# A change to a kernel

A Trainium2 kernel in raw Bass. Each change is traced through the code before it is run; then its result is given, and at the end why.

## The inputs

From the reference program:

~~~python
kernel_name = 'mk_perceiver_d1_seqx_r8_58e566'
~~~

The reference program's inputs, by name, type and shape:

~~~text
x: float32 [32, 64, 256]
ctx_2048: float32 [32, 1601, 256]
L0_xattn_wq: float32 [256, 256]
L0_xattn_bq: float32 [256]
L0_xattn_wkv: float32 [512, 256]
L0_xattn_bkv: float32 [512]
L0_xattn_wp: float32 [256, 256]
L0_xattn_bp: float32 [256]
L0_attn_x_proj_w: float32 [160, 256]
L0_attn_dt_proj_w: float32 [256, 128]
L0_attn_dt_proj_b: float32 [256]
L0_attn_A_log: float32 [256, 16]
L0_attn_D_param: float32 [256]
L0_ffn_gate_w: float32 [64, 256]
L0_ffn_w_gate: float32 [64, 96, 256]
L0_ffn_w_up: float32 [64, 96, 256]
L0_ffn_w_down: float32 [64, 256, 96]
~~~

## The kernel

This version passes the check below. Parts that the changes do not touch are left out, as marked.

~~~python
from contextlib import ExitStack
import numpy as np
import concourse.bass as bass
from concourse import mybir
F32 = mybir.dt.float32
F32R = mybir.dt.float32r
BF16 = mybir.dt.bfloat16
U32 = mybir.dt.uint32
ALU = mybir.AluOpType
ACT = mybir.ActivationFunctionType
AX = mybir.AxisListType
P = 128
B, N, D = 32, 64, 256
M = 1601
H, DH = 16, 16
DT = D // P
TOK = B * N
PAIRS = TOK // P
HG = 8
STRIPS = 4
MP = 1602
KT = (M + P - 1) // P
CHUNKS = [(c, min(512, M - c)) for c in range(0, M, 512)]
CHUNKS_FIRST, CHUNKS_LAST = (0, 1), (2, 3)
NS, R = 16, 128
E, TOPK, FF = 64, 8, 96
CAP = 2 * TOK * TOPK // E
CT = CAP // P
MAGIC = 12582912.0
EPS = 1e-5
STEPS = 4
SLOTS = STEPS * STRIPS
PV_SPLIT = [0, 4, 7, 10, 13]
V_UNITS = [[t for t in (2 * u, 2 * u + 1) if t < KT] for u in range((KT + 1) // 2)]
V_OF_STEP = {0: [4, 5, 6], 1: [0, 1, 2, 3], 2: [4, 5, 6], 3: [0, 1, 2, 3]}
TURNED_BY = [(t - first) % 2 for first, end in zip(PV_SPLIT, PV_SPLIT[1:]) for t in range(first, end)]
def a_order():
    order = []
# ... lines 39 to 66 stand in the diff
    return at
b_at, dve_at, act_at, pool_at = (in_order(o) for o in (B_ORDER, DVE_ORDER, ACT_ORDER, POOL_ORDER))
def up_at(i, j, t):
    e = TURNED_BY[t]
    per = TURNED_BY.count(e)
    return e, (i * STEPS + j) * per + TURNED_BY[:t + 1].count(e)
def two_before(i, j, t):
    return (i, j, t - 2) if t >= 2 else (i, j - 1, KT - 2 + t) if j else (i - 1, STEPS - 1, KT - 2 + t)
def keys_in(t):
    return min(P, M - t * P)
def after(eng, sem, value):
    if isinstance(value, int) and value <= 0:
        return
    eng.wait_ge(sem, value)
class Chain:
    def __init__(self, eng, sem, turn, per, pause=None):
        self.eng, self.sem, self.base, self.per, self.n, self.pause = eng, sem, turn * per, per, 0, pause
    def __call__(self, ins):
        self.n += 1
        ins.then_inc(self.sem, 1)
        self.eng.wait_ge(self.sem, self.base + self.n)
    def carried(self, ins=None):
        if ins is not None:
            self(ins)
        self.n += 1
        self.eng.memset(self.pause, 0.0).then_inc(self.sem, 1)
    def end(self):
        assert self.n == self.per, self.n
def over_pairs(eng, body):
    body(0, True, False, True)
    body(1, True, True, True)
    with eng.Fori(2, PAIRS - 1) as i:
        body(i, True, True, True)
    body(PAIRS - 1, True, True, False)
    body(PAIRS, False, True, False)
def pieces(i, slot, cur, prev, nxt):
    j, s = divmod(slot, STRIPS)
    old = (i - 1, 3) if j == 0 else (i, j - 1)
    tiles = list(range(PV_SPLIT[s], PV_SPLIT[s + 1])) if (prev if j == 0 else cur) else []
    k = v = None
    if cur and (j < 3 or nxt):
        k = (i, j + 1, s) if j < 3 else (i + 1, 0, s)
        if s < len(V_OF_STEP[j]):
            v = {0: (i, 0), 1: (i, 1), 2: (i, 1), 3: (i + 1, 0)}[j] + (V_OF_STEP[j][s],)
    return j, s, old, tiles, k, v
def left_over(i, slot, cur, prev, nxt):
    if slot == 0:
        return None, ((i, 0, V_OF_STEP[3][3]) if cur else None)
    j, s, old, tiles, k, v = pieces(i, slot - 1, cur, prev, nxt)
    return (None, v) if s == 3 else (k, None)
def mixer_phase(nc, io, dram):
    with ExitStack() as ctx:
        def sb(name, shape, dt=F32):
            return ctx.enter_context(nc.sbuf_tensor("sb_" + name, shape, dt))
        def sem(name):
            return ctx.enter_context(nc.semaphore(name))
        wqT = sb("wqT", [P, DT, D])
        wpT = sb("wpT", [P, DT, D])
        wkvT = sb("wkvT", [P, DT, 2 * D])
        xpT = sb("xpT", [P, DT, R + 2 * NS])
        dpT = sb("dpT", [P, D])
        gateT = sb("gateT", [P, DT, E])
        cols = sb("cols", [P, 4, DT])
        bv_row = sb("bv_row", [P, D])
        bp_row = sb("bp_row", [P, D])
        A = sb("A", [P, DT, NS])
        ident = sb("ident", [P, P])
        headmask = sb("headmask", [P, HG])
        before = sb("before", [P, P], BF16)
        ones = sb("ones", [P, P], BF16)
        iota_e = sb("iota_e", [P, E])
        tokid = sb("tokid", [P, 1])
        tile_rows = sb("tile_rows", [P, 1])
        pause, pause_q, pause_p = (sb(n, [P, 1]) for n in ("pause", "pause_q", "pause_p"))
        neg_half = sb("neg_half", [P, 1])
        ctxT = [sb(f"ctxT{n}", [P, DT, M]) for n in range(2)]
        K_hi = [sb(f"K_hi{n}", [P, MP], F32R) for n in range(2)]
        K_lo = [sb(f"K_lo{n}", [P, MP], F32R) for n in range(2)]
        V = [sb(f"V{n}", [P, KT, D]) for n in range(2)]
        Q_hi = [sb(f"Q_hi{n}", [P, HG, N], F32R) for n in range(2)]
# ... lines 147 to 195 left out
        O = ctx.enter_context(nc.psum_tensor("O", [P, 512], F32))
# ... lines 197 to 246 left out
        def _(sp):
# ... lines 248 to 256 left out
            def body(i, cur, prev, nxt):
                if cur and nxt:
# ... lines 259 to 269 left out
                if cur and nxt:
# ... lines 271 to 277 left out
            sp.wait_ge(x3_out, 32 * PAIRS)
        @block.gpsimd
        def _(pool):
# ... lines 281 to 327 left out
            def body(i, cur, prev, nxt):
                if cur:
                    spread_q(i, 1)
                if cur and nxt:
# ... lines 332 to 342 left out
                if cur and nxt:
# ... lines 344 to 357 left out
            pool.wait_ge(scattered, 16 * TOPK * PAIRS)
        @block.tensor
        def _(pe):
# ... lines 361 to 375 left out
            def turn_x(i):
                take(0, a_at(i, "XQ"))
                pe.wait_ge(lnq_up, i + 1)
                for k in range(DT):
                    ins = pe.transpose(W[:, k * P:(k + 1) * P], lnq[:, k * P:(k + 1) * P], ident[:])
                ins.then_inc(bank_full[0], 1)
            def q_mm(i):
                take(0, a_at(i, "Q"))
                pe.wait_ge(bank_free[0], a_at(i, "XQ"))
                for g in range(2):
                    for k in range(DT):
                        ins = pe.matmul(W[:, g * P:(g + 1) * P], wqT[:, k, g * P:(g + 1) * P], xqT[:, k, :],
                                        start=(k == 0), stop=(k == DT - 1))
                ins.then_inc(bank_full[0], 1)
# ... lines 390 to 398 left out
            def v_mm(i, b, unit):
                take(0, a_at(i, "V", b, unit))
# ... lines 401 to 412 left out
                for c in chunks:
                    c0, cn = CHUNKS[c][0], min(512, MP - CHUNKS[c][0])
                    for n, (lhs, rhs) in enumerate(((Q_hi, K_hi), (Q_hi, K_lo), (Q_lo, K_hi))):
                        ins = pe.matmul(S[:, c0:c0 + cn], lhs[j % 2][:, 2 * s:2 * s + 2, :].rearrange("p h n -> p (h n)"),
                                        rhs[j % 2][:, c0:c0 + cn], start=(n == 0), stop=(n == 2))
                if chunks[-1] == len(CHUNKS) - 1:
                    ins.then_inc(s_done, 1)
            def turn(i, j, t):
                n = KT * j + t
                pe.wait_ge(exp_done, i * SLOTS + STRIPS * (j + 1))
                e, count = up_at(*two_before(i, j, t))
                after(pe, t_up[e], count)
                for s in range(STRIPS):
                    ins = pe.transpose(PT[n % 2][0:keys_in(t), s * P:(s + 1) * P],
                                       probs[j % 2][s][:, t * P:t * P + keys_in(t)], ident[:])
                ins.then_inc(t_done, 1)
            def times_v(i, j, t):
                n = KT * j + t
                b, g = divmod(j, 2)
                e, count = up_at(i, j, t)
                pe.wait_ge(t_up[e], count)
                if t == 0:
                    after(pe, o_up, i * STEPS + j)
                    pe.wait_ge(bank_free[0], a_at(i, "V", b, 6))
                for s in range(STRIPS):
                    ins = pe.matmul(O[32 * s:32 * s + 32, 0:P],
                                    V[b][0:keys_in(t), t, g * P + 32 * s:g * P + 32 * s + 32],
                                    probsT[n % 2][0:keys_in(t), s * P:(s + 1) * P],
                                    start=(t == 0), stop=(t == KT - 1))
                ins.then_inc(pv_done, 1)
            def turn_o(i, j):
                part, value = (0, a_at(i, "O", j)) if j < 2 else (1, b_at(i, f"O{j}"))
                take(part, value)
                pe.wait_ge(o_up, i * STEPS + j + 1)
                pe.transpose(W[:, 0:P], OT[:], ident[:]).then_inc(bank_full[part], 1)
            def turn_two(i, name, src, ready, value):
                take(1, b_at(i, name))
                pe.wait_ge(ready, value)
                for k in range(DT):
                    ins = pe.transpose(W[:, k * P:(k + 1) * P], src(k), ident[:])
                ins.then_inc(bank_full[1], 1)
            def rest(i, slot, middle):
                at = (slot, middle)
                if at == (5, False):
                    turn_two(i, "oqT", lambda k: oq[:, k * P:(k + 1) * P], dve_up, dve_at(i, "OQ"))
                if at == (5, True):
                    take(1, b_at(i, "proj"))
                    pe.wait_ge(bank_free[1], b_at(i, "oqT"))
                    for k in range(DT):
                        ins = pe.matmul(W[:, 0:D], oqT[:, k, :], wpT[:, k, :], start=(k == 0), stop=(k == DT - 1))
                    ins.then_inc(bank_full[1], 1)
                if at == (6, False):
                    turn_two(i, "ln2T", lambda k: ln2[:, k * P:(k + 1) * P], dve_up, dve_at(i, "LN2"))
                if at == (6, True):
                    take(1, b_at(i, "xp"))
                    pe.wait_ge(bank_free[1], b_at(i, "ln2T"))
                    for k in range(DT):
                        pe.matmul(W[:, 0:P], xpT[:, k, 0:R], ln2T[:, k, :], start=(k == 0), stop=(k == DT - 1))
                    for k in range(DT):
                        ins = pe.matmul(W[0:2 * NS, P:2 * P], xpT[:, k, R:R + 2 * NS], ln2T[:, k, :],
                                        start=(k == 0), stop=(k == DT - 1))
                    ins.then_inc(bank_full[1], 1)
                if at == (7, False):
                    take(1, b_at(i, "dt"))
                    pe.wait_ge(bank_free[1], b_at(i, "xp"))
                    for h in range(DT):
                        ins = pe.matmul(W[:, h * P:(h + 1) * P], dpT[:, h * P:(h + 1) * P], dlT[:], start=True, stop=True)
                    ins.then_inc(bank_full[1], 1)
                if at == (13, True):
                    turn_two(i, "yT", lambda k: y[:, k, :], dve_up, dve_at(i, "Y1"))
                if at == (14, False):
                    turn_two(i, "ln3T", lambda k: ln3[:, k * P:(k + 1) * P], dve_up, dve_at(i, "LN3"))
                if at == (14, True):
                    take(1, b_at(i, "logits"))
                    pe.wait_ge(bank_free[1], b_at(i, "ln3T"))
                    for k in range(DT):
                        ins = pe.matmul(W[:, 0:E], ln3T[:, k, :], gateT[:, k, :], start=(k == 0), stop=(k == DT - 1))
                    ins.then_inc(bank_full[1], 1)
                if at == (15, False):
                    take(1, b_at(i, "pos"))
# ... lines 493 to 515 stand in the diff
                last[0] = (bank_free[0], a_at(i, "V", 0, 3)) if cur else (bank_free[1], b_at(i - 2, "pos"))
                for slot in range(SLOTS):
                    j, s, old, tiles, k, v = pieces(i, slot, cur, prev, nxt)
                    if cur:
# ... lines 520 to 528 stand in the diff
                    if cur:
                        scores(i, j, s, CHUNKS_LAST)
                    for t in tiles[:2]:
                        turn(*old, t)
                    if k and s == 3:
                        k_mm(*k)
                    if v and s < 3:
                        v_mm(*v)
                    for n, t in enumerate(tiles[:2]):
                        times_v(*old, t)
                        if tiles[n + 2:n + 3]:
                            turn(*old, tiles[n + 2])
                        if n == 0:
                            middle(i, slot, cur, prev, nxt)
                    if not tiles:
                        middle(i, slot, cur, prev, nxt)
                    if k and s < 3:
                        k_mm(*k)
                    if v and s == 3:
                        v_mm(*v)
                    for t in tiles[2:]:
                        times_v(*old, t)
            over_pairs(pe, body)
        @block.scalar
        def _(act):
            act.preload_act_table_set("natural_log_exp_and_others")
            act.wait_ge(w_in, 16 * len(loads))
            act.activation(A[:], A[:], ACT.Exp).then_inc(a_set, 1)
            act.wait_ge(a_set, 1)
            act.mul(A[:], A[:], -1.0).then_inc(a_set, 1)
            act.wait_ge(a_set, 2)
            def k_up(i, j, c):
                g = j % 2
                c0, cn = CHUNKS[c]
                act.wait_ge(bank_full[0], a_at(i, "K", j, c))
                after(act, s_done, i * SLOTS + STRIPS * (j - 1))
                act.activation(K_hi[j % 2][:, c0:c0 + cn], W[:, 0:cn], ACT.Identity,
                               bias=cols[:, BK, g:g + 1]).then_inc(k_hi_up, 1)
            def turned(i, j, t):
                n = KT * j + t
                act.wait_ge(t_done, i * STEPS * KT + n + 1)
                after(act, pv_done, i * STEPS * KT + n - 1)
                act.activation(probsT[n % 2][0:keys_in(t), :], PT[n % 2][0:keys_in(t), :], ACT.Copy).then_inc(t_up[0], 1)
            def soft(i, j, s):
                q = STRIPS * j + s
                act.wait_ge(max_done, i * SLOTS + q + 1)
                after(act, t_done, i * STEPS * KT + KT * (j - 1))
                act.activation(probs[j % 2][s][:], S[:, 0:M], ACT.Exp, bias=negmax[:, q:q + 1],
                               accum_out=den[:, q:q + 1]).then_inc(exp_done, 1)
            def o_up_(i, j):
                act.wait_ge(pv_done, i * STEPS * KT + KT * (j + 1))
                if j == 0:
                    after(act, bank_full[1], b_at(i - 1, "O3"))
                elif j == 3:
                    act.wait_ge(bank_full[1], b_at(i, "O2"))
                else:
                    act.wait_ge(bank_full[0], a_at(i, "O", j - 1))
                act.activation(OT[:], O[:, 0:P], ACT.Copy).then_inc(o_up, 1)
            def rest(i, slot):
                if slot == 7:
                    act.wait_ge(dve_up, dve_at(i, "EZ"))
                    act.activation(lz, ez1, ACT.Ln).then_inc(act_up, 1)
                for h, half, used in {8: [(0, 0, "U"), (0, 1, "U")], 9: [(1, 0, "S00")],
                                      10: [(1, 1, "S01")]}.get(slot, []):
                    act.wait_ge(dve_up, dve_at(i, used))
                    for n in range(NS // 2):
                        m = half * (NS // 2) + n
                        ins = act.activation(abar[half][:, n, :], dt_[:, h, :], ACT.Exp, scale=A[:, h, m:m + 1])
                    ins.then_inc(act_up, 1)
            for c in range(4):
                k_up(0, 0, c)
            def body(i, cur, prev, nxt):
                for slot in range(SLOTS):
                    j, s, old, tiles, k, v = pieces(i, slot, cur, prev, nxt)
                    last_k, _ = left_over(i, slot, cur, prev, nxt)
                    if last_k:
                        k_up(*last_k)
                    if slot % 4 == 0 and (prev if slot < 8 else cur):
                        o_up_(*((i - 1, 2), (i - 1, 3), (i, 0), (i, 1))[j])
                    for t in tiles[:1]:
# ... lines 609 to 626 left out
        def _(dve):
# ... lines 628 to 658 left out
            def x_up(i):
                dve.wait_ge(bank_full[0], a_at(i, "XQ"))
                dve.tensor_copy(xqT[:].rearrange("p k t -> p (k t)"), W[:, 0:D]).then_inc(bank_free[0], 1)
            def split_q(i):
                link = Chain(dve, dve_q2, i, 2)
                dve.wait_ge(bank_full[0], a_at(i, "Q"))
                after(dve, q_up, i * 2 * STEPS)
                link(dve.tensor_scalar(q_f[:, 0, :], W[:, 0:P], cols[:, BQ, 0:1], DH ** -0.5, ALU.add, ALU.mult))
                dve.tensor_scalar(q_f[:, 1, :], W[:, P:2 * P], cols[:, BQ, 1:2], DH ** -0.5, ALU.add, ALU.mult)\
                   .then_inc(bank_free[0], 1)
                dve.wait_ge(bank_free[0], a_at(i, "Q"))
                link(dve.tensor_copy(q_hi[:].bitcast(F32R), q_f[:]))
                dve.tensor_tensor(q_lo[:], q_f[:], q_hi[:], ALU.subtract).then_inc(q_split, 1)
                link.end()
# ... lines 673 to 679 left out
            def v_up(i, b, unit):
                tiles = V_UNITS[unit]
                dve.wait_ge(bank_full[0], a_at(i, "V", b, unit))
                after(dve, pv_done, (i - 1) * STEPS * KT + 2 * KT * (b + 1))
                dve.tensor_copy(V[b][0:keys_in(tiles[-1]), tiles[0]:tiles[-1] + 1, :].rearrange("p t d -> p (t d)"),
# ... lines 685 to 694 left out
            def norm_o(i, j):
                b, g = divmod(j, 2)
                link = Chain(dve, dve_o, i * STEPS + j, 1)
                part, value = (0, a_at(i, "O", j)) if j < 2 else (1, b_at(i, f"O{j}"))
                rd = rden[:, STRIPS * j:STRIPS * (j + 1)]
                dve.wait_ge(exp_done, i * SLOTS + STRIPS * (j + 1))
                link(dve.reciprocal(rd, den[:, STRIPS * j:STRIPS * (j + 1)]))
                dve.wait_ge(bank_full[part], value)
                for h in range(2):
                    rows = slice(h * N, (h + 1) * N)
                    ins = dve.tensor_tensor(
                        o_tok[b * N:(b + 1) * N, g * P:(g + 1) * P].rearrange("n (s h d) -> n s h d", h=2, d=DH)[:, :, h, :],
                        W[rows, 0:P].rearrange("n (s h d) -> n s h d", h=2, d=DH)[:, :, h, :],
                        rd[rows, :].unsqueeze(2).to_broadcast([N, STRIPS, DH]), ALU.mult)
                ins.then_inc(bank_free[part], 1)
                link.end()
# ... lines 711 to 713 left out
            def empty(i, slot, middle, link):
                at = (slot, middle)
                if at == (5, False):
                    copy_out(i, "oqT", oqT[:].rearrange("p k t -> p (k t)"), W[:, 0:D])
                if at == (5, True):
                    dve.wait_ge(xr_in, 16 * (i + 1))
                    link(dve.tensor_tensor(x_res[:], x_res[:], bp_row[:], ALU.add))
                    dve.wait_ge(bank_full[1], b_at(i, "proj"))
                    dve.tensor_tensor(x2[:], W[:, 0:D], x_res[:], ALU.add).then_inc(bank_free[1], 1)
                if at == (6, False):
                    copy_out(i, "ln2T", ln2T[:].rearrange("p k t -> p (k t)"), W[:, 0:D])
                if at == (6, True):
                    after(dve, bc_out, 16 * i)
                    dve.wait_ge(bank_full[1], b_at(i, "xp"))
                    link(dve.tensor_copy(dlT[:], W[:, 0:P]))
                    dve.tensor_copy(BCT[:], W[0:2 * NS, P:2 * P]).then_inc(bank_free[1], 1)
                if at == (7, False):
                    dve.wait_ge(bank_full[1], b_at(i, "dt"))
                    link(dve.tensor_scalar(z[:, 0, :], W[:, 0:P], cols[:, DTB, 0:1], None, ALU.add))
                    dve.tensor_scalar(z[:, 1, :], W[:, P:2 * P], cols[:, DTB, 1:2], None, ALU.add).then_inc(bank_free[1], 1)
                if at == (13, True):
                    after(dve, x3_out, 32 * i)
                    dve.wait_ge(bank_full[1], b_at(i, "yT"))
                    dve.tensor_tensor(x3[:], W[:, 0:D], x2[:], ALU.add).then_inc(bank_free[1], 1)
                if at == (14, False):
                    copy_out(i, "ln3T", ln3T[:].rearrange("p k t -> p (k t)"), W[:, 0:D])
                if at == (14, True):
                    dve.wait_ge(bank_full[1], b_at(i, "logits"))
                    dve.tensor_reduce(st[:, 24:25], W[:, 0:E], AX.X, ALU.max, negate=True).then_inc(dve_up, 1)
                if at == (15, False):
                    dve.wait_ge(bank_full[1], b_at(i, "pos"))
                    link(dve.tensor_tensor(slotv[:], W[:, 0:E], base_e[:], ALU.add))
                    dve.tensor_tensor(base_e[:], W[:, E:2 * E], base_e[:], ALU.add).then_inc(bank_free[1], 1)
            def states(half):
                return slice(half * (NS // 2), (half + 1) * (NS // 2))
            def scan(i, h, half, link):
                dve.wait_ge(act_up, act_at(i, f"AB{h}{half}"))
                link(dve.memset(abar[half].rearrange("p n (b t) -> p n b t", b=2)[:, :, :, 0:1], 0.0))
                dve.wait_ge(pool_up, pool_at(i, f"BX{h}"))
                flat = bx[:, states(half), :].rearrange("p n t -> p (n t)")
                dve.tensor_tensor_scan(flat, abar[half].rearrange("p n t -> p (n t)"), flat, 0.0,
                                       ALU.mult, ALU.add).then_inc(dve_up, 1)
            def times_c(i, h, half, link):
                dve.wait_ge(dve_up, dve_at(i, f"S{h}{half}"))
                mine = bx[:, states(half), :]
                link(dve.tensor_tensor(mine, mine, BC[:, NS:2 * NS, :][:, states(half), :], ALU.mult))
            def sum_states(i, h, half, link):
                part = (y, oqT)[half][:, h, :]
                mine = bx[:, states(half), :]
                link(dve.tensor_reduce(part, mine.rearrange("p n t -> p t n"), AX.X, ALU.add))
                if half == 0:
                    dve.scalar_tensor_tensor(part, ln2T[:, h, :], cols[:, DP, h:h + 1], part, ALU.mult, ALU.add)\
                       .then_inc(dve_y, 1)
                else:
                    dve.wait_ge(dve_y, i * DT + h + 1)
                    dve.tensor_tensor(y[:, h, :], y[:, h, :], part, ALU.add).then_inc(dve_up, 1)
            def rest(i, slot, link):
                def up(ins):
                    ins.then_inc(dve_up, 1)
                if slot == 4:
                    dve.wait_ge(bank_free[1], b_at(i, "O3"))
                    link(dve.tensor_tensor(oq[:], o_tok[:], bv_row[:], ALU.add))
                    up(quantise(link, oq[:], oq[:], 4))
                if slot == 5:
                    dve.wait_ge(bank_free[1], b_at(i, "proj"))
                    up(dve.bn_stats(st[:, 40:46], x2[:]))
                    dve.wait_ge(dve_up, dve_at(i, "X2"))
                    link.carried()
                    link(dve.bn_aggr(st[:, 46:48], st[:, 40:46]))
                    up(dve.tensor_scalar(st[:, 8:9], st[:, 47:48], EPS, None, ALU.add))
                    dve.wait_ge(pool_up, pool_at(i, "R2"))
                    up(dve.tensor_scalar(ln2[:], x2[:], st[:, 46:47], st[:, 9:10], ALU.subtract, ALU.mult))
                if slot == 7:
                    dve.wait_ge(act_up, act_at(i, "EXPZ"))
                    up(dve.tensor_scalar(ez1, ez, 1.0, None, ALU.add))
                    dve.wait_ge(dve_up, dve_at(i, "EZ"))
                    link(dve.scalar_tensor_tensor(negz, ez1, 1.0, ez, ALU.subtract, ALU.subtract))
                    dve.wait_ge(act_up, act_at(i, "LNZ"))
                    link(dve.tensor_tensor(negz, lz, negz, ALU.subtract))
                    link(dve.scalar_tensor_tensor(dt_[:], z[:], 0.0, negz, ALU.max, ALU.add))
                    up(dve.tensor_tensor(u[:], dt_[:], ln2T[:], ALU.mult))
# ... lines 795 to 802 stand in the diff
                    up(moments(link, x3[:], 16, 48))
                    dve.wait_ge(pool_up, pool_at(i, "R3"))
                    up(dve.tensor_scalar(ln3[:], x3[:], st[:, 54:55], st[:, 17:18], ALU.subtract, ALU.mult))
                if slot == 14:
                    dve.wait_ge(bank_free[1], b_at(i, "logits"))
                    link(dve.reciprocal(st[:, 26:27], st[:, 25:26]))
                    link.carried(dve.tensor_scalar(pr[:], pr[:], st[:, 26:27], None, ALU.mult))
                    link.carried(dve.max(top[:], pr[:]))
                    link.carried(dve.max_index(topi[:], top[:], pr[:]))
                    link(dve.match_replace(pr2[:], top[:], pr[:], -1.0))
                    up(dve.tensor_scalar(sel[:], pr2[:], 0.0, None, ALU.is_lt))
                if slot == 15:
                    idx, slot_, pos, ok, low, out_ = (topf[:, n, :] for n in range(6))
                    link(dve.tensor_copy(idx, topi[:]))
                    for t in range(TOPK):
                        ins = dve.scalar_tensor_tensor(junk[:, t], iota_e[:], idx[:, t:t + 1], slotv[:], ALU.is_equal,
                                                       ALU.mult, accum_out=slot_[:, t:t + 1])
                    link(ins)
                    link(dve.scalar_tensor_tensor(pos, idx, -float(CAP), slot_, ALU.mult, ALU.add))
                    link(dve.tensor_scalar(ok, pos, float(CAP), None, ALU.is_lt))
                    link(dve.tensor_tensor(scores_all[:, bass.ds(i * TOPK, TOPK)], top[:], ok, ALU.mult))
                    link(dve.tensor_scalar(low, pos, float(CAP - 1), None, ALU.min))
                    link(dve.scalar_tensor_tensor(low, idx, float(CAP), low, ALU.mult, ALU.add))
                    link(dve.tensor_copy(slots_all[:, bass.ds(i * TOPK, TOPK)], low))
                    link(dve.tensor_scalar(out_, ok, -float(2 * E * CAP), float(2 * E * CAP), ALU.mult, ALU.add))
                    link(dve.tensor_tensor(out_, out_, slot_, ALU.add))
# ... lines 829 to 841 stand in the diff
                for slot in range(SLOTS):
                    j, s, old, tiles, k, v = pieces(i, slot, cur, prev, nxt)
                    last_k, last_v = left_over(i, slot, cur, prev, nxt)
                    if last_k:
                        k_low(*last_k)
                    if last_v:
                        v_up(*last_v)
                    if slot == 13 and prev:
# ... lines 850 to 858 stand in the diff
                    if cur:
                        strip_max(i, j, s)
                    for t in tiles[1:2]:
                        turned(*old, t)
                    if slot == 7 and prev:
                        dve.wait_ge(bank_free[1], b_at(i - 1, "dt"))
                        dve.scalar_tensor_tensor(negz, z[:], -1.0, z[:], ALU.mult, ALU.min).then_inc(dve_up, 1)
                    if k and s == 3:
                        k_low(*k)
                    if v and s < 3:
                        v_up(*v)
                    if slot == 8 and cur:
# ... lines 871 to 885 stand in the diff
            over_pairs(dve, body)
def expert_phase(nc, io, dram):
    with ExitStack() as ctx:
        def sb(name, shape, dt=F32):
            return ctx.enter_context(nc.sbuf_tensor("sb_" + name, shape, dt))
        def sem(name):
            return ctx.enter_context(nc.semaphore(name))
        ident = sb("ident2", [P, P])
        pause = sb("pause2", [P, 1])
        table = sb("table_sb", [E, CAP])
        idx_all = sb("idx_all", [P, E * CT], U32)
        idx = [sb(f"idx{n}", [P, CT], U32) for n in range(2)]
        xg = [[sb(f"xg{n}_{c}", [P, D]) for c in range(CT)] for n in range(2)]
        xT = [sb(f"xT{n}", [P, DT, CAP]) for n in range(2)]
        wgu = [sb(f"wgu{n}", [P, DT, 2 * FF]) for n in range(2)]
        wd = [sb(f"wd{n}", [FF, D]) for n in range(2)]
        sg = sb("sg", [FF, CAP])
        hid = [sb(f"hid{n}", [FF, CAP]) for n in range(2)]
        ys = [sb(f"ys{n}", [P, CT, D]) for n in range(2)]
        XT = [ctx.enter_context(nc.psum_tensor(f"XT{k}", [P, CAP], F32)) for k in range(DT)]
        G = ctx.enter_context(nc.psum_tensor("G", [P, CAP], F32))
        U = ctx.enter_context(nc.psum_tensor("U", [P, CAP], F32))
        Y = [ctx.enter_context(nc.psum_tensor(f"Y{k}", [P, 2, D], F32)) for k in range(2)]
        e_const = sem("e_const")
        tab_in = sem("tab_in")
        tab_t = sem("tab_t")
        tab_up = sem("tab_up")
        w_in = [sem(f"ew_in{n}") for n in range(2)]
        idx_up = sem("idx_up")
        x_in = [sem(f"ex_in{n}") for n in range(2)]
        xt_done = sem("xt_done")
        xt_up = [sem("xt_up_act"), sem("xt_up_dve")]
        gu_done = sem("gu_done")
        sg_up = sem("sg_up")
        hid_up = sem("hid_up")
        y_done = sem("y_done")
        y_up = [sem("y_up_act"), sem("y_up_dve")]
        y_out = [sem(f"y_out{n}") for n in range(2)]
        block = ctx.enter_context(nc.Block())
        def over_experts(eng, body):
            for e in range(2):
                body(e, e)
            with eng.Fori(1, E // 2 - 1) as two:
                for n in range(2):
                    body(2 * two + n, n)
            for e in range(E - 2, E):
                body(e, e % 2)
        def x_count(e, n):
            return (e - n) * (16 * CT // 2) + 16 * CT
        def w_count(e, n):
            return (e - n) * 16 + 32
        @block.sync
        def _(sp):
            sp.dma_start(table[:], dram["table"].rearrange("(e c) o -> e (c o)", e=E)).then_inc(tab_in, 16)
            def body(e, n):
                after(sp, gu_done, e - 1)
                sp.dma_start(wgu[n][:], io["wgu"][bass.ds(e, 1)].rearrange("o (k p) f -> p (o k) f", p=P)).then_inc(w_in[n], 16)
                after(sp, y_done, e - 1)
                sp.dma_start(wd[n][:], io["wdT"][bass.ds(e, 1)].rearrange("o f d -> (o f) d")).then_inc(w_in[n], 16)
                if isinstance(e, int) and e == 0:
                    return
                store(e - 1, 1 - n)
            def store(e, n):
                for m in range(2):
                    sp.wait_ge(y_up[m], e + 1)
                sp.dma_start(dram["y"][bass.ds(e * CAP, CAP), :].rearrange("(c p) d -> p c d", p=P), ys[n][:]).then_inc(y_out[n], 16)
            over_experts(sp, body)
            store(E - 1, (E - 1) % 2)
            for n in range(2):
                sp.wait_ge(y_out[n], 16 * (E // 2))
        @block.gpsimd
        def _(pool):
            pool.memset(ident[:], 0.0).then_inc(e_const, 1)
            pool.wait_ge(e_const, 1)
            pool.affine_select(out=ident[:], in_=ident[:], compare_op=ALU.not_equal, fill=1.0, base=0,
                               pattern=[[-1, P]], channel_multiplier=1).then_inc(e_const, 1)
            pool.wait_ge(tab_up, 1)
            def body(e, n):
                if not (isinstance(e, int) and e < 2):
                    pool.wait_ge(x_in[n], x_count(e, n) - 16 * CT)
# ... lines 966 to 975 left out
        def _(pe):
# ... lines 977 to 990 left out
            def body(e, n):
# ... lines 992 to 1000 left out
                if not (isinstance(e, int) and e == E - 1):
# ... lines 1002 to 1010 left out
        def _(act):
            def body(e, n):
                if n == 0 and isinstance(e, int) and e == 0:
# ... lines 1014 to 1016 left out
                if not (isinstance(e, int) and e == E - 1):
                    turned(e + 1, 1 - n)
                act.wait_ge(y_done, e + 1)
                if not (isinstance(e, int) and e < 2):
# ... lines 1021 to 1028 left out
        def _(dve):
# ... lines 1030 to 1036 left out
            def body(e, n):
                if n == 0 and isinstance(e, int) and e == 0:
# ... lines 1039 to 1043 left out
                if not (isinstance(e, int) and e == E - 1):
                    turned(e + 1, 1 - n)
                dve.wait_ge(y_done, e + 1)
                if not (isinstance(e, int) and e < 2):
# ... lines 1048 to 1050 left out
def combine_phase(nc, io, dram, out):
    with ExitStack() as ctx:
        def sb(name, shape, dt=F32):
            return ctx.enter_context(nc.sbuf_tensor("sb_" + name, shape, dt))
        def sem(name):
            return ctx.enter_context(nc.semaphore(name))
# ... lines 1057 to 1070 left out
        def over_tiles(eng, body):
            for i in range(2):
                body(i, i)
            with eng.Fori(1, PAIRS // 2) as two:
# ... lines 1075 to 1077 left out
        def _(sp):
            def load(i, n):
                if not (isinstance(i, int) and i < 2):
# ... lines 1081 to 1087 left out
            for n in range(2):
                sp.wait_ge(o_out[n], 16 * (PAIRS // 2))
        @block.gpsimd
        def _(pool):
            pool.memset(zeros[:], 0.0).then_inc(zero_up, 1)
            pool.wait_ge(zero_up, 1)
            def body(i, n):
                if not (isinstance(i, int) and i < 2):
# ... lines 1096 to 1117 left out
def perceiver(nc, ins, out):
    with ExitStack() as ctx:
        dram = {
# ... lines 1121 to 1125 left out
            "slots_sb": ctx.enter_context(nc.sbuf_tensor("slots_all", [P, PAIRS * TOPK], U32)),
            "scores_sb": ctx.enter_context(nc.sbuf_tensor("scores_all", [P, PAIRS * TOPK], F32)),
# ... lines 1128 to 1162 left out
~~~

## The check

Each version is built for the chip and then run in the instruction-level simulator with its race detector on. The run must end, and the outputs must be finite and agree with the reference within bounds. A version can fail by a data race, a semaphore race, a deadlock, NaN or inf, wrong values, a read of memory that it has not written, or a refusal by the build. The simulator fills memory that was never written with NaN and refuses most reads of bytes that still belong to an earlier tile.

## Change 1, to the kernel above

~~~diff
--- before.py
+++ after.py
@@ -39,28 +39,28 @@
     for slot in range(SLOTS):
         j, s = divmod(slot, STRIPS)
         if slot == 12:
-            order.append(("O", 1))
-        if slot == 13:
             order.append(("Q",))
         k = [("K", (j + 1) % STEPS, s)]
         v = [("V", 1 if j in (1, 2) else 0, V_OF_STEP[j][s])] if s < len(V_OF_STEP[j]) else []
         order += k if s == 3 else v
-        if slot == 8:
-            order.append(("O", 0))
-        if slot == 12:
-            order.append(("XQ",))
+        order += {8: [("O", 0)], 11: [("XQ",)], 12: [("O", 1)]}.get(slot, [])
         order += v if s == 3 else k
     return order
 A_ORDER = a_order()
 assert A_ORDER.index(("V", 0, 6)) < A_ORDER.index(("K", 1, 3)) and A_ORDER.index(("V", 1, 6)) < A_ORDER.index(("K", 3, 3))
-AHEAD = A_ORDER[A_ORDER.index(("V", 0, 0)):]
+AHEAD = [use for use in A_ORDER[A_ORDER.index(("XQ",)):] if use[0] != "O"]
 B_ORDER = ["O2", "O3", "oqT", "proj", "ln2T", "xp", "dt", "yT", "ln3T", "logits", "pos"]
 DVE_ORDER = ["OQ", "X2", "V2", "LN2", "Z", "EZ", "U", "S00", "S01", "Y0", "S10", "S11", "Y1", "V3", "LN3", "LOGITS", "SEL", "ROUTE"]
 ACT_ORDER = ["EXPZ", "LNZ", "AB00", "AB01", "AB10", "AB11"]
 POOL_ORDER = ["R2", "BX0", "BX1", "R3"]
 B_LINKS = 48
 def a_at(i, *name):
-    return len(AHEAD) + (i - (name in AHEAD)) * len(A_ORDER) + A_ORDER.index(name) + 1
+    if isinstance(i, int) and i == 0 and name in AHEAD:
+        return AHEAD.index(name) + 1
+    at = len(AHEAD) + (i - (name in AHEAD)) * len(A_ORDER) + A_ORDER.index(name) + 1
+    if isinstance(i, int) and i == PAIRS - 1:
+        at -= sum(use in AHEAD for use in A_ORDER[:A_ORDER.index(name)]) * (name not in AHEAD)
+    return at
 def in_order(order):
     def at(i, name):
         return i * len(order) + order.index(name) + 1
@@ -493,23 +493,23 @@
                     pe.wait_ge(dve_up, dve_at(i, "SEL"))
                     pe.matmul(W[:, 0:E], before[:], sel[:], start=True, stop=True)
                     pe.matmul(W[:, E:2 * E], ones[:], sel[:], start=True, stop=True).then_inc(bank_full[1], 1)
+            turn_x(0)
+            q_mm(0)
             for c in range(STRIPS):
-                if c == 1:
-                    q_mm(0)
                 first, second = (v_mm, (0, 0, V_OF_STEP[3][c])), (k_mm, (0, 0, c))
                 if c == 3:
                     first, second = second, first
                 first[0](*first[1])
-                if c == 0:
-                    turn_x(0)
                 second[0](*second[1])
             def middle(i, slot, cur, prev, nxt):
                 if slot == 8 and cur:
                     turn_o(i, 0)
                 if slot == 4 and prev:
                     turn_o(i - 1, 3)
-                if slot == 12 and cur and nxt:
+                if slot == 11 and cur and nxt:
                     turn_x(i + 1)
+                if slot == 12 and cur:
+                    turn_o(i, 1)
                 if prev:
                     rest(i - 1, slot, True)
             def body(i, cur, prev, nxt):
@@ -520,9 +520,7 @@
                         scores(i, j, s, CHUNKS_FIRST)
                     if slot == 1 and prev:
                         turn_o(i - 1, 2)
-                    if slot == 12 and cur:
-                        turn_o(i, 1)
-                    if slot == 13 and cur and nxt:
+                    if slot == 12 and cur and nxt:
                         q_mm(i + 1)
                     if prev:
                         rest(i - 1, slot, False)
@@ -795,8 +793,8 @@
                 for step, h, half in {8: [(scan, 0, 0), (times_c, 0, 0)],
                                       9: [(sum_states, 0, 0), (scan, 0, 1)],
                                       10: [(times_c, 0, 1), (sum_states, 0, 1)],
-                                      11: [(scan, 1, 0), (times_c, 1, 0)],
-                                      12: [(sum_states, 1, 0), (scan, 1, 1), (times_c, 1, 1)]}.get(slot, []):
+                                      11: [(scan, 1, 0), (times_c, 1, 0), (sum_states, 1, 0)],
+                                      12: [(scan, 1, 1), (times_c, 1, 1)]}.get(slot, []):
                     step(i, h, half, link)
                 if slot == 13:
                     dve.wait_ge(bank_free[1], b_at(i, "yT"))
@@ -829,13 +827,11 @@
                     after(dve, scattered, 16 * TOPK * i)
                     up(dve.tensor_copy(sc_idx[:], out_))
             norm_q(0)
+            x_up(0)
+            split_q(0)
             for c in range(STRIPS):
-                if c == 1:
-                    split_q(0)
                 if c < 3:
                     v_up(0, 0, V_OF_STEP[3][c])
-                if c == 0:
-                    x_up(0)
                 k_low(0, 0, c)
             def body(i, cur, prev, nxt):
                 link = Chain(dve, dve_b, i - 1, B_LINKS, pause[:])
@@ -850,9 +846,7 @@
                         sum_states(i - 1, 1, 1, link)
                     if slot == 1 and prev:
                         norm_o(i - 1, 2)
-                    if slot == 12 and cur:
-                        norm_o(i, 1)
-                    if slot == 13 and cur and nxt:
+                    if slot == 12 and cur and nxt:
                         split_q(i + 1)
                     if prev:
                         empty(i - 1, slot, False, link)
@@ -871,15 +865,17 @@
                         norm_o(i, 0)
                     if slot == 4 and prev:
                         norm_o(i - 1, 3)
-                    if slot == 12 and cur and nxt:
+                    if slot == 11 and cur and nxt:
                         x_up(i + 1)
+                    if slot == 12 and cur:
+                        norm_o(i, 1)
                     if prev:
                         empty(i - 1, slot, True, link)
                     for t in tiles[3:4]:
                         turned(*old, t)
                     if prev:
                         rest(i - 1, slot, link)
-                    if slot == 3 and cur and nxt:
+                    if slot == 2 and cur and nxt:
                         norm_q(i + 1)
                 if prev:
                     link.end()
~~~

### Trace

1. Hunks in order.
 - `a_order`: Q moves to the head of slot 12, XQ to slot 11, O1 to the middle of slot 12. `AHEAD` now starts at XQ and drops "O". `a_at` gains cases for i = 0 and i = PAIRS-1. These are counts on `bank_full[0]`/`bank_free[0]`, which guard PSUM tensor W.
 - PE prologue: `turn_x(0)` and `q_mm(0)` come first. `middle`: `turn_x(i+1)` at 11, `turn_o(i,1)` at 12.
 - PE body: `q_mm(i+1)` at 12; the old `turn_o(i,1)` is gone from there.
 - DVE `rest`: `sum_states(1,0)` moves from slot 12 to 11 (bx, y, dve_b, dve_y).
 - DVE prologue: `x_up(0)`, `split_q(0)` come first.
 - DVE body: `split_q` at 12, `x_up` at 11, `norm_o(i,1)` in the middle of 12, `norm_q(i+1)` at slot 2 (was 3).

2. The new list, from index 0: V04 K10 V05 K11 V06 K12 K13 V10 K20 V11 K21 V12 K22 K23 V13 V14 O0(16) K30 V15 K31 V16 K32 K33(22) XQ(23) Q(24) V00(25) O1(26) K00(27) V01 K01 V02 K02 K03(32) V03(33). The length is 34. Both asserted orders hold: 4 < 6 and 20 < 22. AHEAD is XQ Q V00 K00 V01 K01 V02 K02 K03 V03, so 10 entries.

3. Do the counts match the uses? For i = 0, XQ..V03 give 1..10. V04 of pair 0 is 10+0+0+1 = 11. O1 of pair 0 is 37. XQ of pair 1 is 10+0+23+1 = 34, which is 10 prologue uses plus the 24th of body 0. V03 of pair 1 is 44, and V04 of pair 1 is 10+34+1 = 45. In a middle trip, i = 5, O1 is 10+170+27 = 207, between V00 of pair 6 (206) and K00 of pair 6 (208). The counts are consecutive.

4. Last pair, i = 15: no AHEAD use is issued in that body (`nxt` false makes k and v None for j = 3, and turn_x/q_mm are guarded). O1 is then the 24th A use: 10+510+24. The formula gives 10+510+27 minus the AHEAD entries before index 26 (XQ, Q, V00 = 3), which is equal. Names before index 23 subtract nothing. `last[0]` uses V03 of pair 15, an AHEAD name with no subtraction: 10+14·34+34 = 520, the true total then. In body 16, `o_up_(15,2)` waits for `a_at(15,"O",1)` with the integer 15, so it gets the corrected value. Fori covers 2..14, so i there never equals 15; i+1 = 15 appears only with AHEAD names. The counts close.

5. Does PE issue in that order? Slot 11 (s = 3): `k_mm` K33, then `middle` XQ, no v. Slot 12 (s = 0): `q_mm` before scores LAST, `v_mm` V00, `times_v` t0, `middle` O1, `k_mm` K00. This matches. No B use lies in slots 11 or 12 (`rest` has 5, 6, 7, 13, 14, 15). The prologue gives XQ, Q, V00, K00, V01, K01, V02, K02, K03, V03, with c = 3 swapped, as in AHEAD.

6. Does DVE drain in the same order? Slot 11: `k_low` K33 (s = 3), then `x_up`. Slot 12: left-overs are None (slot 11 has s = 3 and no v), then `split_q`, strip_max, `v_up` V00, `norm_o(i,1)`. Slot 13 opens with `k_low` K00. In the prologue: XQ, Q, V00, K00, V01, K01, V02, K02, K03, then V03 at slot 0 through `left_over`. Both orders agree, so no drain waits for a later fill.

7. Does `turn_o(i,1)` at slot 12 wait in a circle? It needs `o_up` ≥ 4i+2. ACT runs `o_up_(i,1)` at the start of slot 12, after pv_done for step 1, finished on PE in slot 11, and after `bank_full[0]` O0. PE's `times_v(i,2,0)` already waits for the same `o_up`, so O is not overwritten before its copy. DVE does `turned` t1 before `norm_o`, and t3 after; PE turns t3 only after `middle`. This is the shape of slot 8 with O0.

8. OT: ACT's next write, `o_up_(i,2)`, waits for `bank_full[0]` at O1, the completed transpose. `norm_o(i,1)` still runs before the OQ reader in the next body's slot 4, behind `bank_free[1]` O3 and in order on DVE. This closes.

9. `xqT`: `x_up(i+1)` waits for XQ of i+1. TensorE completes matmuls in program order (the Trainium skill, tensor engine page), so Q of pair i, the last reader, is done. `q_mm(i+1)` waits for `bank_free[0]` at XQ and PE's scores FIRST come before it.

10. `split_q(i+1)` at slot 12 overwrites q_f, q_hi, q_lo. `after(dve, q_up, i * 2 * STEPS)` demands all 8 spreads of pair i. The spread for step 3 is needed by scores at slot 12 itself. PE's scores FIRST precede `q_mm`, so the extra waiting adds no cycle in the printed lines. The inner link waits and `bank_free[0]` at Q order q_f for the split.

11. `sum_states(1,0)` keeps its place between times_c(1,0) and scan(1,1); only the slot boundary moves. The number of links is unchanged, so B_LINKS = 48 still fits `end`. Half 0 does not increment dve_up, so S10, S11, Y1 stay in order on dve_up. Its bx read follows times_c by link wait. `sum_states(1,1)` at 13 still finds dve_y.

12. `norm_q(i+1)` at the end of slot 2: does it need anything produced at slot 3? It needs the x load and probably a Pool step; the bodies of both are left out. Pool runs `spread_q(i, 1)`, then a block under `if cur and nxt:`, the same condition as norm_q, which fits its helper coming before any later spread. On SP the first block is also `cur and nxt`. If SP put a ctxT load that waits for K13 (slot 3) before the x load, DVE would stop before `k_low` K12 in slot 3 and the loop would close. The printed lines do not show such an order. Its `lnq_up` is due at slot 11, long after either slot.

13. lnq overwrite: turn_x(i) ran in body i-1's slot 11, drained by DVE's `x_up` before this norm_q, so the old lnq is already read.

14. Prologue needs: turn_x(0) reads ident and q_mm reads wqT before any v_mm. `lnq_up` is waited for; the waits on ident and weights are in PE's left-out opening lines. Nothing printed shows them to be inside v_mm.

15. Forecast: the riskiest new access is the transpose of O1 into W between V00 and K00; `take(0, a_at(i, "O", 1))` with matching counts (37 for pair 0, 10+510+24 for pair 15) closes it. The residual doubt is the earlier norm_q against left-out SP and Pool lines, where a fault would be a deadlock. All printed counts and orders agree, so a pass is expected.

Verdict before the run: it passes the check (chance of passing: 80 in 100).

### Result

The version passed the check.

## Why change 1 passed

A near version deadlocked:

~~~text
DeadlockException: Deadlock detected!
simulate(): machine quiescent with 44 timeline(s) still parked — deadlock:
  core 0 I-169: parked on SemWait { wait: SyncWait { sync_type: semaphore, id: 128, ant_name: Some("dve_up"), wait_mode: sem_ge_imm, wait_value: Some(267), wait_reg: None }, receive_overhead_ns: 0 }
  core 0 I-404: parked on SemWait { wait: SyncWait { sync_type: semaphore, id: 128, ant_name: Some("dve_up"), wait_mode: sem_ge_imm, wait_value: Some(266), wait_reg: None }, receive_overhead_ns: 35 }
[cut]
~~~

From that version to this one:

~~~diff
--- before.py
+++ after.py
@@ -58,5 +58,8 @@
     if isinstance(i, int) and i == 0 and name in AHEAD:
         return AHEAD.index(name) + 1
-    return len(AHEAD) + (i - (name in AHEAD)) * len(A_ORDER) + A_ORDER.index(name) + 1
+    at = len(AHEAD) + (i - (name in AHEAD)) * len(A_ORDER) + A_ORDER.index(name) + 1
+    if isinstance(i, int) and i == PAIRS - 1:
+        at -= sum(use in AHEAD for use in A_ORDER[:A_ORDER.index(name)]) * (name not in AHEAD)
+    return at
 def in_order(order):
     def at(i, name):
~~~

The risky spot is the last pair. For i = 15 the body issues no `AHEAD` use: `turn_x` and `q_mm` need `nxt`, and `pieces` gives no `k` or `v` at j = 3. O1 now stands at index 26 of `A_ORDER`, behind XQ, Q and V00, so three uses counted ahead of it never occur. The `PAIRS - 1` branch subtracts them: 10 + 510 + 27 - 3 = 544, the true total.

The near version lacks only that branch, so `a_at(15, "O", 1)` gave 547. `norm_o(15, 1)` waits for `bank_full[0]` at that value, which 544 increments cannot reach. DVE likely parks there, in the middle of slot 12 of the last full body; ACT's `o_up_(15, 2)` asks for 547 too. The message fits: 266 = 14·18 + 14 is V3 and 267 is LN3 of pair 14, both produced in slot 13 of that body. It is cut before any `bank_full` entry, so the parked wait on 547 is inferred.

In the old kernel O1 preceded V00, the start of the old `AHEAD`, so the plain formula was exact there. The deciding rule is from the code: a waited count must cover the use it waits for and must be one that the increments issued can reach.

On a chip. No chip run of this version is shown, and a pass in the simulator leaves that open.

The trace in hindsight. The forecast was right. Step 4 decided it, with the skipped uses XQ, Q and V00 and 10+510+24 = 544 for the last O1. The counts 37, 34, 44, 45, 206 to 208, 520 and 544 recount the same. Steps 10, 12 and 14 leaned on left-out lines: the Pool spreads, the SP and Pool work around `norm_q`, and the opening waits on PE. The pass settles for the simulator that the earlier `norm_q` at slot 2 and the earlier `split_q` close no cycle, and that the prologue order finds its inputs.

To carry over. When a use moves behind others in a counted order, recount its wait value in the first and last trips, where some of those others are skipped or were issued in the prologue.
